# A change to a kernel

A Trainium2 kernel in Tile for eight cores. Each change is traced through the code before it is run; then its result is given, and at the end why.

## The inputs

From the reference program:

~~~python
kernel_name = 'mk_macaron_d1_jaxref_r4_82be6f'
~~~

The reference program's inputs, by name, type and shape, before any split over the cores:

~~~text
L0_attn_x: bfloat16 [16, 1024, 256]
L0_attn_W_qkv: bfloat16 [256, 768]
L0_attn_b_qkv: bfloat16 [768]
L0_attn_W_out: bfloat16 [256, 256]
L0_attn_b_out: bfloat16 [256]
L0_ffn_slot_init: bfloat16 [64, 256]
L0_ffn_w1: bfloat16 [512, 128]
L0_ffn_b1: bfloat16 [128]
L0_ffn_w2: bfloat16 [128, 64]
L0_ffn_b2: bfloat16 [64]
L0_ffn_tau: bfloat16 [1]
L0_ffn_Wih: bfloat16 [768, 256]
L0_ffn_Whh: bfloat16 [768, 256]
L0_ffn_bih: bfloat16 [768]
L0_ffn_bhh: bfloat16 [768]
L0_ffn_wq: bfloat16 [256, 64]
L0_ffn_bq: bfloat16 [64]
L0_ffn_wk: bfloat16 [256, 64]
L0_ffn_bk: bfloat16 [64]
L0_ffn_wv: bfloat16 [256, 256]
L0_ffn_bv: bfloat16 [256]
L0_ffn_ln_g: bfloat16 [256]
L0_ffn_ln_b: bfloat16 [256]
L0_ffn_wvp: bfloat16 [256, 256]
L0_ffn_bvp: bfloat16 [256]
L0_ffn_wo: bfloat16 [256, 256]
L0_ffn_bo: bfloat16 [256]
~~~

## The kernel

This version passes the check below. Parts that the changes do not touch are left out, as marked.

~~~python
# ... lines 1 to 3 stand in the diff
from concourse.libnrt import PhysicalAddress, logical_to_physical_core_id
from concourse.replica_groups import get_dma_mask_from_physical
F32 = mybir.dt.float32
BF = mybir.dt.bfloat16
I32 = mybir.dt.int32
AF = mybir.ActivationFunctionType
OP = mybir.AluOpType
AX = mybir.AxisListType
NT = 8
D = 256
EPS = 1e-5
PE, PEH, HELD = "pe", "peh", "held"
# ... lines 16 to 18 left out
CHUNKS = (((0, 4), (4, 4)), ((0, 4), (4, 2), (6, 2)))
# ... lines 20 to 22 left out
def bc(ap, n):
    return ap.unsqueeze(len(ap.shape)).to_broadcast(list(ap.shape) + [n])
class K:
    def __init__(self, tc, ins, outs, pools):
        self.tc, self.nc, self.out = tc, tc.nc, outs[0]
        self.ins = {k: v[tuple(slice(None) for _ in v.shape)] for k, v in ins.items()}
        self.__dict__.update(pools)
# ... lines 30 to 35 stand in the diff
        self.cost = 0
        self.banks = "msoss"
        self.last_gelu = None
        self.after = None
        self.last_pe = None
        self.order = mybir.DependencyInfo(mybir.DependencyClass.NoSync, mybir.DependencyReason.DATA)
    def P(self, shape, dt=F32, bank=None):
        if self.wide and bank:
            which = bank
        elif self.wide:
            which = self.banks[self.rr % len(self.banks)]
            self.rr += 1
        else:
            which = "m"
        full = {"m": 512, "o": 512, "s": 1024}[which]
        pool = {"m": self.pm, "o": self.po, "s": self.ps}[which]
        n = 1
        for s in shape[1:]:
            n *= s
        if dt == BF:
            t = pool.tile([128, 2 * full], BF, name="p" + which, tag="p" + which)
        else:
            t = pool.tile([128, full], F32, name="p" + which, tag="p" + which)
        ap = t[0:shape[0], 0:n]
        if len(shape) == 3:
            ap = ap.rearrange("p (a b) -> p a b", b=shape[2])
        elif len(shape) == 4:
            ap = ap.rearrange("p (a b c) -> p a b c", b=shape[2], c=shape[3])
        return ap
    def gap(self, n):
        if not self.wide:
            for _ in range(n):
                yield
    def copy(self, out, in_, eng=None):
        if eng is None:
            eng = "v"
            if self.wide:
                self.ev_rr += 1
                eng = "av"[self.ev_rr % 2]
        if eng == "a":
            self.nc.scalar.copy(out, in_)
        else:
            self.nc.vector.tensor_copy(out, in_)
    def chain(self, m):
# ... lines 80 to 82 left out
        if self.last_pe is not None:
            self.tc.add_manual_dep(m.ins, self.last_pe.ins.name, self.order, reason="program order")
        self.last_pe = m
    def tr(self, out, in_, ident):
        self.cost += 115
        self.chain(self.nc.tensor.transpose(out, in_, ident))
    def mm(self, out, lhsT, rhs, start, stop, skip=False):
        n = 1
        for d in rhs.shape[1:]:
            n *= d
        self.cost += max(n * 0.84, 56) + 4
        m = self.nc.tensor.matmul(out, lhsT, rhs, start=start, stop=stop, skip_group_check=skip)
        if self.hold is not None:
            self.tc.add_manual_dep(m.ins, self.hold.ins.name, self.order, reason="preparation comes second")
        self.chain(m)
        self.last_mm = m
    def load(self):
        nc, ins, c = self.nc, self.ins, self.const
        I = lambda n: ins["L0_ffn_" + n]
# ... lines 102 to 105 left out
        self.id = c.tile([128, 128], BF, name="id")
# ... lines 107 to 157 left out
        self.bvc = col("bvc", I("bv"), 2, s)
        self.bc_ = col("lbc", I("ln_b"), 2, s)
        self.bvpc = col("bvpc", I("bvp"), 2, s)
# ... lines 161 to 168 left out
    def prep_early(self):
        nc, c = self.nc, self.const
        self.ones = c.tile([128, 128], BF, name="ones")
# ... lines 172 to 192 left out
    def prep_tau(self):
        nc, c = self.nc, self.const
        ta = c.tile([128, 1], F32, name="ta")
        nt = c.tile([128, 1], F32, name="nt")
        m = nc.vector.tensor_scalar(nt[:], self.tau[:], -1.0, None, OP.mult)
        self.tc.add_manual_dep(m.ins, self.last_stats.ins.name, self.order, reason="not ahead of the layer norm")
# ... lines 199 to 204 left out
    def prep_slots(self):
# ... lines 206 to 210 left out
        nc.gpsimd.tensor_tensor(bs[:, 0:4], self.bihc[:, 0:4], self.bhhc[:, 0:4], OP.add)
        nc.gpsimd.tensor_scalar(bs[:, 4:6], self.bhhc[:, 4:6], 0.5, None, OP.mult)
        nc.gpsimd.tensor_copy(self.gh[:, 4:6, :], bc(self.bihc[:, 4:6], 64))
        p = self.P([128, 6, 64])
        for j in range(6):
            cs = slice(j * 128, (j + 1) * 128)
            for k in range(2):
                self.mm(p[:, j, :], self.whhT[:, k, cs], self.ST[:, k, :], k == 0, k == 1)
# ... lines 219 to 222 left out
    def prep_out(self):
        nc, c = self.nc, self.const
        self.bqkf = c.tile([64, 2], F32, name="bqkf")
        nc.gpsimd.tensor_copy(self.bqkf[:], self.bqk[:])
        w2o = c.tile([128, 2, 256], BF, name="w2o")
        M = c.tile([128, 2, 256], BF, name="M")
        gf = c.tile([128, 2], F32, name="gf")
        nc.gpsimd.tensor_copy(gf[:], self.gc[:])
        p = self.P([128, 2, 256])
        for j in range(2):
            for k in range(2):
                self.mm(p[:, j, :], self.wvpT[:, k, j * 128:(j + 1) * 128], self.wo[:, k, :], k == 0, k == 1)
        self.copy(w2o[:], p, "a")
# ... lines 236 to 242 stand in the diff
        p = self.P([128, 2, 256])
        for j in range(2):
            for k in range(2):
                self.mm(p[:, j, :], cen[:, 0 if j == k else 1, :], M[:, k, :], k == 0, k == 1)
        self.IM = c.tile([128, 2, 512], BF, name="IM")
        nc.gpsimd.memset(self.IM[:, :, 0:256], 0.0)
# ... lines 249 to 258 stand in the diff
        nc.gpsimd.tensor_copy(self.WV[:, :, 0:256], self.wv[:])
        p = self.P([128, 2, 256])
        for j in range(2):
            for k in range(2):
                self.mm(p[:, j, :], self.wvT[:, k, j * 128:(j + 1) * 128], self.IM[:, k, 256:512], k == 0, k == 1)
        self.copy(self.WV[:, :, 256:512], p, "a")
# ... lines 265 to 278 stand in the diff
        w2o, rep = self.w2o, self.rep
        p = self.P([64, 256])
        for k in range(2):
            self.mm(p, rep[:, k, :], w2o[:, k, :], k == 0, False)
# ... lines 283 to 289 stand in the diff
        self.mask = c.tile([128, 2], F32, name="mask")
        v = self.idf[:].rearrange("p (r a e) -> p a r e", a=2, e=16)
        for a in range(2):
            nc.vector.tensor_reduce(self.mask[:, a:a + 1], v[:, a], AX.XY, OP.add)
# ... lines 294 to 301 left out
        nc.gpsimd.tensor_copy(bva[:], bc(self.bvac[:], 128))
        p = self.P([128, 256])
        for k in range(2):
            self.mm(p, bva[:, k, :], self.wout[:, k, :], k == 0, False)
        self.mm(p, self.ones[0:1, :], self.boutr[:], False, True)
        self.bor2 = c.tile([128, 256], F32, name="bor2")
        self.copy(self.bor2[:], p, "a")
        yield
    def ln(self, x, n0, n1, xn, ctx):
        nc, w = self.nc, self.work
        k = n1 - n0
        st = w.tile([128, k, 6], F32, name="st6x")
# ... lines 314 to 320 stand in the diff
                yield
        r = self.rsqrt(mv[:, :, 1], [128, k])
        yield
        if self.wide:
            nb = w.tile([128, k], F32, name="nb")
            nc.vector.scalar_tensor_tensor(nb[:], mv[:, :, 0], -1.0, r[:], OP.mult, OP.mult)
        for i in range(k):
            if self.wide and i % 4 == 1:
                nc.scalar.activation(xn[:, n0 + i, :], x[:, n0 + i, :], AF.Identity, bias=nb[:, i:i + 1],
                                     scale=r[:, i:i + 1])
            else:
                nc.vector.tensor_scalar(xn[:, n0 + i, :], x[:, n0 + i, :], mv[:, i, 0:1], r[:, i:i + 1],
# ... lines 333 to 338 stand in the diff
        v = w.tile(shape, F32, name="rv")
        y = w.tile(shape, F32, name="ry")
        t = w.tile(shape, F32, name="rt")
        nc.vector.tensor_scalar(v[:], var, EPS, None, OP.add)
        nc.vector.tensor_scalar(y[:].bitcast(I32), v[:].bitcast(I32), -0.5, float(0x5F1FFFF9), OP.mult, OP.add)
        kk, cc = self.KK, self.CC
# ... lines 345 to 347 left out
        nc.vector.scalar_tensor_tensor(y[:], t[:], cc, y[:], OP.subtract, OP.mult)
        nc.vector.scalar_tensor_tensor(u[:], t[:], cc, u[:], OP.subtract, OP.mult)
        nc.vector.scalar_tensor_tensor(t[:], y[:], 0.5 * kk ** 3, u[:], OP.mult, OP.mult)
        nc.vector.scalar_tensor_tensor(y[:], t[:], 1.5 * kk, y[:], OP.subtract, OP.mult)
        return y
    KK, CC = 0.703952253, 2.38924456
    RS = 0.5 * KK ** 3
    def rsqrt1(self, var):
        nc, w = self.nc, self.work
        v, y, t, z, u = [w.tile([64, 1], F32, name=n) for n in ("r1v", "r1y", "r1t", "r1z", "r1u")]
        nc.vector.tensor_scalar(v[:], var, EPS, None, OP.add)
        nc.vector.tensor_scalar(y[:].bitcast(I32), v[:].bitcast(I32), -0.5, float(0x5F1FFFF9), OP.mult, OP.add)
        nc.vector.scalar_tensor_tensor(t[:], y[:], v[:], y[:], OP.mult, OP.mult)
        nc.vector.scalar_tensor_tensor(z[:], t[:], self.CC, y[:], OP.subtract, OP.mult)
# ... lines 362 to 372 stand in the diff
        for i in order:
            for c_ in range(2):
                self.last_tr8 = nc.tensor.transpose(p[c_][:, i, :], src[:, n0 + i, c_ * 128:(c_ + 1) * 128], self.id[:])
        for c_ in range(2):
            self.copy(dst[:, c_, :], p[c_].rearrange("p a b -> p (a b)"), engs[c_])
    def ln_psum(self, p, n0, xn):
# ... lines 379 to 388 left out
        order = [x for j in range(h) for x in (j, h + j)]
        for i in order:
            if i >= h:
                nc.scalar.activation(xn[:, n0 + i, :], p[i], AF.Identity, bias=nb[:, i:i + 1], scale=r[:, i:i + 1])
            else:
                self.last_xn = nc.vector.tensor_scalar(xn[:, n0 + i, :], p[i], mv[:, i, 0:1], r[:, i:i + 1],
                                                       OP.subtract, OP.mult)
        return order
    def ffn_route(self, x, n0, n1, st, upto=NT):
        nc, w, c = self.nc, self.work, self.act
        k = n1 - n0
        if "xn" not in st:
            st["xn"] = c.tile([128, NT, D], BF, name="xn")
            st["al"] = c.tile([128, NT, 64], BF, name="al")
            st["aT"] = c.tile([64, NT, 128], BF, name="aT")
        xn, al, aT = st["xn"], st["al"], st["aT"]
        xT = w.tile([128, 2, k * 128], BF, name="xT")
        if self.wide:
            hT = w.tile([128, k * 128], BF, name="hT")
        def trans(i0):
            m = min(4, k - i0)
# ... lines 410 to 418 stand in the diff
            cols = slice(i0 * 128, (i0 + m) * 128)
            for c_ in range(2):
                self.mm(p, self.w1a[:, c_, :], xT[:, c_, cols], c_ == 0, c_ == 1)
            if self.wide:
                self.last_gelu = nc.scalar.activation(hT[:, cols], p, AF.Gelu, bias=self.hb[:])
            else:
                nc.vector.tensor_copy(self.hp[:, (n0 + i0) * 128:(n0 + i0 + m) * 128], p)
        if self.wide:
            for i0 in range(0, k, 4):
                yield from self.ln(x, n0 + i0, n0 + i0 + 4, xn, st)
                yield from trans(i0)
                hidden(i0)
            self.table(AF.Exp, self.last_gelu)
            yield "hidden"
            self.hold = self.last_mm
            for i0 in range(0, k, 4):
                yield from self.route4(hT, i0, n0 + i0, al, aT, st)
            self.hold = None
            return
        yield from self.ln(x, n0, n1, xn, st)
        for i0 in range(0, k, 4):
            yield from trans(i0)
        for i0 in range(0, k, 4):
            hidden(i0)
            yield (PE if i0 < k - 4 else None)
# ... lines 444 to 453 left out
    def route4(self, hT, i0, n0, al, aT, st, k=4):
# ... lines 455 to 464 left out
        nc.vector.tensor_tensor(d[:], pl, bc(m8[:, :, 0], 64), OP.subtract)
        e = w.tile([128, k, 64], BF, name="e")
        m = self.last_e = nc.scalar.activation(e[:], d[:], AF.Exp, scale=self.rs[:])
        if self.wide:
            tc.add_manual_dep(m.ins, self.last_gelu.ins.name, self.order, reason="one table at a time")
        sm = w.tile([128, k], F32, name="smx")
        mk = w.tile([128, k, 64], BF, name="mk")
        nc.vector.tensor_tensor(mk[:], pl, bc(m8[:, :, 7], 64), OP.is_ge)
        yield
        yield from self.gap(3)
        nc.vector.tensor_tensor(e[:], e[:], mk[:], OP.mult)
        nc.vector.tensor_reduce(sm[:], e[:], AX.X, OP.add)
        nc.vector.reciprocal(sm[:], sm[:])
        nc.vector.tensor_tensor(al[:, n0:n0 + k, :], e[:], bc(sm[:], 64), OP.mult)
        yield PE
        if self.wide:
            st["late"] = st.get("late", []) + [(n0, k)]
        else:
            self.alpha_t(al, aT, n0, k)
            yield PE
    def table(self, func, after):
# ... lines 486 to 493 stand in the diff
            self.cost += 115
            self.chain(m)
            if after is not None:
                self.tc.add_manual_dep(m.ins, after.ins.name, self.order, reason="not ahead of the slots")
# ... lines 498 to 512 stand in the diff
        self.mm(pd, self.onesf[:], self.tiny[:], True, False, True)
        for n0 in range(0, NT, 4):
            for k in (2, 0, 1):
                for n in range(n0, n0 + 4):
                    lhs = self.ones[:] if k == 2 else xn[:, n, k * 128:(k + 1) * 128]
                    self.mm(pd if k == 2 else pn[:, k, :], lhs, al[:, n, :], self.wide and n == 0 and k == 0,
                            n == NT - 1 and (k == 1 or self.wide and k == 2), True)
            if n0 == 0 and not self.wide:
                yield PEH
        yield HELD
        self.last_pn = self.last_mm
        rc = w.tile([128, 64], F32, name="rc")
        nc.vector.reciprocal(rc[:], pd)
        si = w.tile([128, 2, 64], BF, name="si")
        m = nc.vector.tensor_tensor(si[:], pn, rc[:].unsqueeze(1).to_broadcast([128, 2, 64]), OP.mult)
# ... lines 528 to 534 stand in the diff
            t = self.P([128, 6, 64])
            pz, pg = t[:, 0:4, :], t[:, 4:6, :]
            self.mm(t, self.id[:], self.gh[:], True, False, True)
        th = w.tile([128, 4, 64], F32, name="th")
        for j in range(6):
            cs = slice(j * 128, (j + 1) * 128)
            if j == 4 and self.wide:
                nc.scalar.activation(th[:], pz, AF.Tanh, scale=0.5)
            for k in range(2):
                m = self.last_gate = nc.tensor.matmul(pz[:, j, :] if j < 4 else pg[:, j - 4, :], self.wihT[:, k, cs], si[:, k, :],
                                     start=False, stop=k == 1 and (j == 5 or self.wide and j == 3),
                                     skip_group_check=True)
                self.cost += 60
                self.chain(m)
            if j == 2 and not self.wide:
                yield PEH
        if not self.wide:
            nc.scalar.activation(th[:], pz, AF.Tanh, scale=0.5)
        yield ("gated" if self.wide else HELD)
        if not self.wide:
            yield HELD
            yield HELD
        nn = w.tile([128, 2, 64], F32, name="nn")
        nc.vector.scalar_tensor_tensor(nn[:], th[:, 0:2, :], 1.0, self.hn[:], OP.add, OP.mult)
# ... lines 559 to 566 stand in the diff
        nc.vector.tensor_tensor(z[:], z[:], self.ST[:], OP.mult)
        nc.vector.tensor_scalar(oz[:], th[:, 2:4, :], -0.5, 0.5, OP.mult, OP.add)
        yield
# ... lines 570 to 576 stand in the diff
        else:
            t = self.P([64, 2, 64])
            pqk = (t[:, 0, :], t[:, 1, :])
        for j, wt in enumerate((self.wq, self.wk)):
            for k in range(2):
                m = nc.tensor.matmul(pqk[j], wt[:, k, :], sn[:, k, :], start=k == 0, stop=k == 1)
# ... lines 583 to 585 left out
        nc.vector.tensor_scalar(qk[:, 0, :], pqk[0], self.bqkf[:, 0:1], 0.125, OP.add, OP.mult)
        if tail:
            nc.scalar.activation(qk[:, 1, :], pqk[1], AF.Identity, bias=self.bqkf[:, 1:2])
        else:
            nc.vector.tensor_scalar(qk[:, 1, :], pqk[1], self.bqkf[:, 1:2], None, OP.add)
        yield PE
        vv = w.tile([64, 512], BF, name="vv")
        pv = self.P([64, 512])
        if tail:
            v0 = nc.tensor.matmul(pv, sn[:, 0, :], self.WV[:, 0, :], start=True, stop=False)
# ... lines 596 to 603 stand in the diff
        self.cost += 60
        self.chain(scores)
        if tail:
            self.tc.add_manual_dep(scores.ins, v0.ins.name, self.order, reason="beside q and k's copies")
            m = nc.tensor.matmul(pv, sn[:, 1, :], self.WV[:, 1, :], start=False, stop=False)
            self.tc.add_manual_dep(m.ins, scores.ins.name, self.order, reason="scores first")
            nc.tensor.matmul(pv, self.ones[0:1, 0:64], self.bvr[:], start=False, stop=True)
        mx = w.tile([64, 1], F32, name="mx")
        nc.vector.tensor_reduce(mx[:], ps, AX.X, OP.max, negate=True)
        ea = w.tile([64, 64], F32, name="ea")
        sa = w.tile([64, 1], F32, name="sa")
        m = nc.scalar.activation(ea[:], ps, AF.Exp, bias=mx[:], accum_out=sa[:])
# ... lines 616 to 621 stand in the diff
            yield HELD
        nc.vector.reciprocal(sa[:], sa[:])
        eb = w.tile([64, 64], BF, name="eb")
        nc.vector.tensor_scalar(eb[:], ea[:], sa[:], None, OP.mult)
        yield PE
        pt = self.P([64, 64], BF, "o" if tail else None)
        turned = nc.tensor.transpose(pt, eb[:], self.id[0:64, 0:64])
# ... lines 629 to 632 left out
        yield PE
        py = self.P([64, 512])
        m = nc.tensor.matmul(py, sn[:, 0, :], self.IM[:, 0, :], start=True, stop=False)
        self.cost += 430
        self.chain(m)
        self.tc.add_manual_dep(m.ins, scores.ins.name, self.order, reason="scores first")
        if not self.wide:
            yield PEH
        m = nc.tensor.matmul(py, sn[:, 1, :], self.IM[:, 1, :], start=False, stop=False)
        self.cost += 430
        self.chain(m)
        if tail:
            self.tc.add_manual_dep(m.ins, turned.ins.name, self.order, reason="weights first")
        self.last_py = nc.tensor.matmul(py, et[:], vv[:], start=False, stop=True)
# ... lines 647 to 650 left out
        mv = w.tile([64, 2], F32, name="mv2")
        nc.vector.bn_stats(st6[:], py[:, 0:256])
        nc.vector.bn_aggr(mv[:], st6[:])
        r = self.rsqrt1(mv[:, 1:2])
# ... lines 655 to 660 stand in the diff
        n = 0
        for j, W in enumerate(units):
            p = self.P([128, W, 256])
            act = self.wide and j % 2
            for i in range(W):
                self.mm(p[:, i, :], st["aT"][:, n + i, :], st["SV"][:], True, not act)
                if act:
                    self.mm(p[:, i, :], self.id[:], x[:, n + i, :], False, True)
            if act:
                nc.scalar.copy(out[:, n:n + W, :], p)
            else:
                nc.vector.tensor_tensor(out[:, n:n + W, :], p, x[:, n:n + W, :], OP.add)
            n += W
            yield (PE if n < NT else None)
    def ffn_first(self, x, st):
        nc = self.nc
        pp = []
        for j, bank in enumerate("ssmo"):
            t = self.P([128, 2, 256], bank=bank)
            for i in range(2):
                m = nc.tensor.matmul(t[:, i, :], self.id[:], x[:, 2 * j + i, :], start=i == 0, stop=False,
                                     skip_group_check=True)
# ... lines 683 to 692 stand in the diff
        self.copy(x[:, 0:2, :], pp[0], "v")
        self.copy(x[:, 2:4, :], pp[1], "a")
        self.tr8(xn, 0, xT[:, :, 0:512], order, "mo", "va")
    def ffn_last(self, x, st):
        nc = self.nc
        pp = []
        for j, bank in enumerate("moss"):
            t = self.P([128, 2, 256], bank=bank)
            for i in range(2):
                m = nc.tensor.matmul(t[:, i, :], self.id[:], x[:, 2 * j + i, :], start=i == 0, stop=False,
                                     skip_group_check=True)
                self.tc.add_manual_dep(m.ins, self.last_py.ins.name, self.order, reason="not ahead of the slots")
            pp.append(t)
        for n in range(NT):
            nc.tensor.matmul(pp[n // 2][:, n % 2, :], st["aT"][:, n, :], st["SV"][:], start=False, stop=n % 2 == 1,
                             skip_group_check=True)
        for n0, n1, eng in ((0, 1, "v"), (1, 2, "v"), (2, 4, "a"), (4, 6, "v"), (6, 8, "a")):
            self.copy(x[:, n0:n1, :], pp[n0 // 2][:, n0 % 2:n0 % 2 + n1 - n0, :], eng)
    def last_route(self, O, x1, x2, n0, n1, st):
        nc, w, k = self.nc, self.work, n1 - n0
        xn = st["xn"]
        h = k // 2
        p = []
        for j in range(2):
            t = self.P([128, h, 256], bank="s")
# ... lines 718 to 721 left out
        for c_ in range(2):
# ... lines 723 to 726 left out
            for i in range(k):
                m = nc.tensor.matmul(p[i], oT[:, c_, i * 128:(i + 1) * 128], self.wout[:, c_, :], start=False,
                                     stop=c_ == 1 and i % h == h - 1, skip_group_check=True)
                self.tc.add_manual_dep(m.ins, self.last_av.ins.name, self.order, reason="not ahead of the attention")
        order = self.ln_psum(p, n0, xn)
        xT = w.tile([128, 2, k * 128], BF, name="xT")
# ... lines 733 to 735 left out
        for c_ in range(2):
# ... lines 737 to 740 left out
        for i in range(k):
            m = nc.scalar.copy(x2[:, n0 + i, :], p[i])
            self.tc.add_manual_dep(m.ins, self.last_e.ins.name, self.order, reason="router first")
    def qkv(self, x1, st):
        nc, w, c = self.nc, self.work, self.act
        first = "xn2" in st
        if first:
            xn, xT = st["xn2"], st["xT2"]
        else:
            xn = c.tile([128, NT, D], BF, name="xn")
            xT = w.tile([128, 2, NT * 128], BF, name="xT")
# ... lines 752 to 754 left out
        st.update(q4=q4, k4=k4, V=V, done=set())
        nc.gpsimd.memset(V[:, :, :, 16:17], 1.0)
        def qk(c_, j, s):
            cols = slice(s * 512, s * 512 + 512)
            p = self.P([128, 512], bank="sm"[j])
            for k in range(2):
                self.mm(p, self.wqkv[:, k, j * 256 + c_ * 128:j * 256 + c_ * 128 + 128], xT[:, k, cols], k == 0, k == 1)
            if j == 1 and self.wide:
                nc.scalar.copy(k4[:, c_, s * 512:s * 512 + 128], p[:, 0:128])
                nc.scalar.copy(k4[:, c_, s * 512 + 128:s * 512 + 512], p[:, 128:512])
            elif j == 1:
                self.copy(k4[:, c_, cols], p)
            elif self.wide:
                nc.vector.tensor_scalar(q4[:, 2 * c_, cols], p, self.mask[:, 0:1], self.bqm[:, c_, 0:1], OP.mult, OP.add)
                nc.vector.tensor_scalar(q4[:, 2 * c_ + 1, cols], p, self.mask[:, 1:2], self.bqm[:, c_, 1:2], OP.mult, OP.add)
            else:
                t = w.tile([128, 512], BF, name="cq")
                nc.vector.tensor_scalar(t[:], p, self.bqcf[:, c_:c_ + 1], None, OP.add)
                for a in range(2):
                    nc.gpsimd.tensor_scalar(q4[:, 2 * c_ + a, cols], t[:], self.mask[:, a:a + 1], None, OP.mult)
            st["done"].add((c_, j, s))
        def v(n):
            p = self.P([128, 2, 16, 16])
            for i in range(2):
                for k in range(2):
                    self.mm(p[:, i], xT[:, k, (n + i) * 128:(n + i + 1) * 128], self.wqkv[:, k, 512:768], k == 0, k == 1)
            self.after = nc.vector.tensor_copy(V[:, n:n + 2, :, 0:16], p)
            st["done"].update({n, n + 1})
        def bias(n0):
            for n in range(n0, n0 + 4):
# ... lines 785 to 793 stand in the diff
            yield from tokens(4)
        qk(0, 0, 0)
        yield PE
        qk(0, 1, 0)
        yield PE
        if first:
            yield "ready"
            for n in (0, 2):
                v(n)
                yield PE
            bias(0)
            yield "values"
            yield from tokens(4)
        qk(0, 1, 1)
        yield PE
        for n in (4, 6) if first else (0, 2, 4, 6):
            v(n)
            yield PE
        if first:
            yield "rest"
        qk(1, 0, 0)
        yield PE
        for s in range(2):
            qk(1, 1, s)
            yield PE
        for c_ in range(2):
            qk(c_, 0, 1)
            yield PE
# ... lines 822 to 830 stand in the diff
                    for qt in range(n):
                        col = (qt * 4 + h) * 17
                        c0 = (h % 2) * 512 + (j * n + qt) * 128
                        m = self.last_av = nc.tensor.matmul(
                            po[:, col:col + 17], es[h // 2][:, c0:c0 + 128],
                            V[:, kt, (g // 2) * 8 + 2 * h + g % 2, :], start=kt == 0 and h == 0 and qt == 0,
                            stop=kt == 7 and h == 3 and qt == n - 1, skip_group_check=True)
                        self.chain(m)
            if kts[-1] == 7:
                v = po[:, 0:n * 68].rearrange("p (a h e) -> p a h e", h=4, e=17)
                rc = self.rcs[:, st["b"], g, t0:t0 + n, :]
                nc.vector.reciprocal(rc, v[:, :, :, 16])
# ... lines 843 to 848 stand in the diff
                po = self.po.tile([128, 512], F32, name="po", tag="po")
                need(st, (g // 2, 0, t0 // 4))
                for kt in range(0, 8, kk):
                    need(st, (g // 2, 1, kt // 4))
                    pss = [self.ps.tile([128, 1024], F32, name="ps", tag="ps") for _ in range(2)]
                    for j in range(kk):
                        for h in (2, 3, 0, 1):
                            r = 32 * h
                            c0 = (h % 2) * 512 + j * n * 128
                            m = nc.tensor.matmul(pss[h // 2][:, c0:c0 + n * 128],
                                                 k4[r:r + 32, g // 2, (kt + j) * 128:(kt + j + 1) * 128],
                                                 q4[r:r + 32, g, t0 * 128:(t0 + n) * 128], start=True, stop=True)
                            self.chain(m)
                    es = []
                    for i in range(2):
                        e = self.exps.tile([128, 1024], BF, name="e")
# ... lines 865 to 878 stand in the diff
        all_ = self.rcs[:].rearrange("p a b c d -> p (a b c d)")
        m = nc.vector.tensor_reduce(ext[:, 0:1], all_, AX.X, OP.max)
        tc.add_manual_dep(m.ins, self.last_xn.ins.name, self.order, reason="not ahead of the layer norm")
        m = nc.vector.tensor_reduce(ext[:, 1:2], all_, AX.X, OP.min)
        tc.add_manual_dep(m.ins, self.last_xn.ins.name, self.order, reason="not ahead of the layer norm")
# ... lines 884 to 887 left out
        p = self.P([128, 16], bank="o")
        self.mm(p, self.ones[:], ok[:], True, True)
# ... lines 890 to 892 left out
        with tc.collective(replica_groups=GROUPS, shared_outs=[oks[:]], sems=1) as cc:
            (recv,) = cc.sems
            cc.remote_dma_broadcast_einops(oks[:], mine[:], remote_sem=recv, repeat="R p f -> S p R f")
            cc.wait_inc(recv, 16, acquire=[oks[:]])
        return oks
    def verdict(self, oks):
        nc, c = self.nc, self.const
        tot = c.tile([128, 1], F32, name="tot")
        m = nc.vector.tensor_reduce(tot[:], oks[:], AX.XY, OP.add)
        self.tc.add_manual_dep(m.ins, self.last_sv.ins.name, self.order, reason="not ahead of the slots")
# ... lines 903 to 905 left out
    def attention_max(self, st, O):
        nc = self.nc
        q4, k4, V = st["q4"], st["k4"], st["V"]
        for t in range(NT):
            for g in range(4):
                for h in range(4):
# ... lines 912 to 922 left out
                    pt = self.pm.tile([128, 1024], BF, name="pm", tag="pm")
# ... lines 924 to 926 left out
                    po = self.po.tile([128, 512], F32, name="po", tag="po")
# ... lines 928 to 934 left out
        x, st, st2 = self.xin[b], {}, {}
# ... lines 936 to 950 left out
        for c_ in range(2):
# ... lines 952 to 965 left out
    def gather(self, res, b):
# ... lines 967 to 969 left out
        with tc.collective(replica_groups=GROUPS, shared_outs=[every[:]], sems=1) as cc:
            (recv,) = cc.sems
            cc.remote_dma_broadcast_einops(every[:], res[:].rearrange("p n d -> p (n d)"), remote_sem=recv,
                                           repeat="R p f -> S p R f")
            cc.wait_inc(recv, 16, acquire=[every[:]])
# ... lines 975 to 977 left out
    def finish(self, x, st, b):
        tc, nc = self.tc, self.nc
        every = self.every
        dst = self.out.rearrange("(r t) (p n) d -> t p r n d", t=2, n=NT)[b]
        ev = every[:].rearrange("p r (n d) -> p r n d", d=D)
        with tc.collective(replica_groups=GROUPS, shared_outs=[every[:]], sems=len(PIECES)) as cc:
            run(self.ffn_slots(st))
            self.ffn_last(x, st)
            for arm in tc.SwitchCoreId([mybir.EngineType.Pool]):
                rank = arm.logical % 8
                first = arm.logical - rank
# ... lines 989 to 991 left out
                if not rank:
                    cc.wait_entry_barrier(synchronizes=[every[:]])
                for j, (n0, n1) in enumerate(PIECES):
                    n = slice(n0, n1)
                    if rank:
                        cc.remote_dma(ev[:, rank, n, :], x[:, n, :], remote_sem=cc.sems[j], pid=root.pnc,
                                      routing_id=root.rid, dma_engine_mask=masks[rank])
                    else:
                        cc.wait_inc(cc.sems[j], sum(bin(m).count("1") for m in masks[1:]), acquire=[ev[:, :, n, :]])
        for j, (n0, n1) in enumerate(PIECES):
            n = slice(n0, n1)
            (nc.sync if j % 2 else nc.scalar).dma_start(out=dst[:, 0, n, :], in_=x[:, n, :])
            (nc.scalar if j % 2 else nc.sync).dma_start(out=dst[:, 1:8, n, :], in_=ev[:, 1:8, n, :])
# ... lines 1005 to 1007 left out
def kernel(tc, ins, outs):
    with (
        tc.sbuf_pool(name="const", bufs=1) as const,
# ... lines 1011 to 1015 left out
        tc.psum_pool(name="po", bufs=1) as po,
        tc.psum_pool(name="pm", bufs=1) as pm,
    ):
        k = K(tc, ins, outs, dict(const=const, gat=gat, act=act, work=work, exps=exps, ps=ps, po=po, pm=pm))
# ... lines 1020 to 1022 left out
        x1s = x2s = res = k.xin
        Os = [act.tile([128, NT, D], BF, name="O") for _ in range(2)]
        def ffn1(b):
            st = sts[b]
            yield from k.ffn_route(k.xin[b], 0, 8, st)
# ... lines 1028 to 1034 stand in the diff
        def post(b, n0, n1):
            yield from k.outproj(Os[b], x1s[b], x2s[b], n0, n1)
        def fin(b):
            yield from k.ffn_slots(st2s[b])
# ... lines 1039 to 1046 stand in the diff
        lanes = [[], []]
        state = [None, None]
        credit = [0.0]
        def step(i):
            while lanes[i]:
                try:
                    state[i] = next(lanes[i][0])
                    return
                except StopIteration:
                    lanes[i].pop(0)
                    state[i] = PE if lanes[i] else None
        def can(i, pe):
            if not lanes[i]:
                return False
            if pe:
                return state[i] == PEH or (state[i] == PE and state[1 - i] not in (PEH, HELD))
            return state[i] in (None, HELD)
# ... lines 1064 to 1075 left out
        def force(i):
            while state[1 - i] in (PEH, HELD) and state[i] == PE:
                step(1 - i)
            step(i)
        def need(st, *what):
            while not all(x in st["done"] for x in what):
                force(sts.index(st))
        first = ffn1(0)
        k.banks = "s"
        for y in first:
# ... lines 1086 to 1098 stand in the diff
        k.banks = "m"
        steps = k.attention(sts[0], Os[0], need, CHUNKS[0])
        for mark in ("values", "rest"):
            for _ in range(4):
                next(steps)
            for y in first:
                if y == mark:
                    break
        k.chained = True
# ... lines 1108 to 1130 stand in the diff
        k.table(AF.Gelu, k.last_exp)
        for i in range(2):
            while lanes[i]:
                step(i)
        k.tail = True
        k.banks = "s"
        k.last_route(Os[1], x1s[1], x2s[1], CHUNKS[1][-1][0], NT, st2s[1])
        oks = k.sums_safe()
# ... lines 1139 to 1145 stand in the diff
            for b in range(2):
                k.redo(b, Os[b])
~~~

## The check

Each version is built for the chip and then run in the instruction-level simulator with its race detector on. The run must end, and the outputs must be finite and agree with the reference within bounds. A version can fail by a data race, a semaphore race, a deadlock, NaN or inf, wrong values, a read of memory that it has not written, or a refusal by the build. The simulator fills memory that was never written with NaN and refuses most reads of bytes that still belong to an earlier tile. Tile gives a tile its slot at its first write; tiles of one tag take their slots in the order in which the code first writes them, while other ready work may be reordered; a deadlock over slots is found when the kernel is built. The race detector takes semaphore waits and drains, with what follows from them, as order. Queue order serves between TensorE's matmuls and transposes, except in the row-tile case below; on another engine it does not order a compute instruction's write after an earlier compute instruction's read, whatever the distance. It also counts as data races, when nothing orders them, two engines on one PSUM bank and 32-partition quadrant, reads included; two matmuls from different row tiles of one tiling mode into one bank and quadrant; and two Pool instructions in which different Q7 cores both read or both write the same 16 partitions, the cores being counted from each operand's start partition. A wait on an engine's compute instruction covers its earlier compute instructions. Most reads of SBUF or PSUM bytes last written under another tensor's name are refused, padding included.

## Change 1, to the kernel above

~~~diff
--- before.py
+++ after.py
@@ -1,3 +1,4 @@
+import functools
 import concourse.bass as bass
 import concourse.tile as tile
 from concourse import mybir
@@ -30,6 +31,7 @@
         self.wide = True
         self.tail = False
         self.hold = None
+        self.pend = []
         self.chained = False
         self.rr = 0
         self.ev_rr = 0
@@ -236,7 +238,13 @@
         for j in range(2):
             m = nc.scalar.activation(M[:, j, :], p[:, j, :], AF.Copy, scale=gf[:, j:j + 1])
             self.tc.add_manual_dep(m.ins, self.last_e.ins.name, self.order, reason="router first")
+        self.w2o, self.M = w2o, M
+        self.rep = rep = c.tile([128, 4, 64], BF, name="rep")
+        for j, t in enumerate((self.bc_, self.bvpc)):
+            nc.gpsimd.tensor_copy(rep[:, 2 * j:2 * j + 2, :], bc(t[:], 64))
         yield
+    def prep_center(self):
+        nc, c, M = self.nc, self.const, self.M
         cen = c.tile([128, 2, 128], BF, name="cen")
         nc.gpsimd.memset(cen[:, 1, :], -1.0 / 256)
         nc.gpsimd.tensor_scalar(cen[:, 0, :], self.id[:], -1.0 / 256, None, OP.add)
@@ -249,10 +257,7 @@
         for j in range(2):
             nc.gpsimd.tensor_copy(self.IM[:, j, j * 128:(j + 1) * 128], self.id[:])
         nc.scalar.mul(self.IM[:, :, 256:512], p, 0.5 * self.RS)
-        self.w2o = w2o
-        self.rep = rep = c.tile([128, 6, 64], BF, name="rep")
-        for j, t in enumerate((self.bc_, self.bvpc, self.bvc)):
-            nc.gpsimd.tensor_copy(rep[:, 2 * j:2 * j + 2, :], bc(t[:], 64))
+        yield
     def prep_values(self):
         nc, c = self.nc, self.const
         self.WV = c.tile([128, 2, 512], BF, name="WV")
@@ -265,14 +270,11 @@
         yield
     def prep_vbias(self):
         nc, c = self.nc, self.const
-        rep = self.rep
-        self.bvv = c.tile([64, 512], F32, name="bvv")
-        p = self.P([64, 512])
+        p = self.P([1, 512])
         for k in range(2):
-            self.mm(p, rep[:, 4 + k, :], self.IM[:, k, :], k == 0, k == 1)
+            self.mm(p, self.bvc[:, k:k + 1], self.IM[:, k, :], k == 0, k == 1)
         self.bvr = c.tile([1, 512], BF, name="bvr")
-        nc.scalar.copy(self.bvr[:], p[0:1, :])
-        self.copy(self.bvv[:], p, "a")
+        nc.scalar.copy(self.bvr[:], p)
         yield
     def prep_late(self):
         nc, c = self.nc, self.const
@@ -283,7 +285,8 @@
             self.mm(p, rep[:, 2 + k, :], self.wo[:, k, :], False, False)
         self.mm(p, self.ones[0:1, 0:64], self.bor[:], False, True)
         self.cc = c.tile([64, 256], F32, name="cc")
-        nc.scalar.mul(self.cc[:], p, 0.5)
+        m = nc.scalar.mul(self.cc[:], p, 0.5)
+        self.tc.add_manual_dep(m.ins, self.last_e.ins.name, self.order, reason="router first")
         yield
     def prep_attn(self):
         nc, c = self.nc, self.const
@@ -314,7 +317,7 @@
         mv = w.tile([128, k, 2], F32, name="mv")
         for i in range(k):
             m = self.last_stats = nc.vector.bn_stats(st[:, i, :], x[:, n0 + i, :])
-            if self.after is not None and not self.wide:
+            if self.after is not None and ctx.get("b") == 1:
                 self.tc.add_manual_dep(m.ins, self.after.ins.name, self.order, reason="not ahead of the attention")
             nc.vector.bn_aggr(mv[:, i, :], st[:, i, :])
             if self.wide or i % 2:
@@ -333,6 +336,7 @@
                                         OP.subtract, OP.mult)
             if i % 4 == 3 and i < k - 1:
                 yield
+        yield from self.gap(2)
         yield PE
     def rsqrt(self, var, shape):
         nc, w = self.nc, self.work
@@ -362,11 +366,12 @@
         nc.vector.scalar_tensor_tensor(u[:], z[:], v[:], z[:], OP.mult, OP.mult)
         nc.vector.scalar_tensor_tensor(y[:], u[:], 3.0 / self.KK ** 2, z[:], OP.subtract, OP.mult)
         return y
-    def tr4(self, src, n0, c_, dst, n=4):
-        p = self.P([128, n, 128], BF)
+    def tr4(self, src, n0, dst, n=4):
+        p = self.P([128, 2, n, 128], BF)
         for i in range(n):
-            self.tr(p[:, i, :], src[:, n0 + i, c_ * 128:(c_ + 1) * 128], self.id[:])
-        self.copy(dst, p.rearrange("p a b -> p (a b)"))
+            for c_ in range(2):
+                self.tr(p[:, c_, i, :], src[:, n0 + i, c_ * 128:(c_ + 1) * 128], self.id[:])
+        self.copy(dst, p.rearrange("p c a b -> p c (a b)"))
     def tr8(self, src, n0, dst, order, banks, engs):
         nc = self.nc
         p = [self.P([128, len(order), 128], BF, bank) for bank in banks]
@@ -410,9 +415,8 @@
             if self.wide:
                 self.tr8(xn, n0 + i0, xT[:, :, i0 * 128:(i0 + m) * 128], range(m), "ss", "av" if i0 == 0 else "va")
                 return
-            for c_ in range(2):
-                self.tr4(xn, n0 + i0, c_, xT[:, c_, i0 * 128:(i0 + m) * 128], m)
-                yield PE
+            self.tr4(xn, n0 + i0, xT[:, :, i0 * 128:(i0 + m) * 128], m)
+            yield PE
         def hidden(i0):
             m = min(4, k - i0)
             p = self.P([128, m * 128])
@@ -486,8 +490,8 @@
         one = self.work.tile([1, 1], F32, name="one")
         m = self.nc.scalar.activation(one[:], self.ones[0:1, 0:1], func)
         self.tc.add_manual_dep(m.ins, after.ins.name, self.order, reason="table load")
-    def alpha_t(self, al, aT, n0, n, after=None, after_copy=None):
-        p = self.P([64, n, 128], BF)
+    def alpha_t(self, al, aT, n0, n, after=None):
+        p = self.P([64, n, 128], BF, "s")
         nc = self.nc
         for i in range(n):
             m = self.last_tr = self.nc.tensor.transpose(p[:, i, :], al[:, n0 + i, :], self.id[:])
@@ -498,15 +502,14 @@
         if after is None:
             self.copy(aT[:, n0:n0 + n, :], p)
         else:
-            m = nc.scalar.copy(aT[:, n0:n0 + n, :], p)
-            self.tc.add_manual_dep(m.ins, after_copy.ins.name, self.order, reason="not ahead of the slots")
+            return aT[:, n0:n0 + n, :], p
     def ffn_slots(self, st):
         nc, w, c = self.nc, self.work, self.act
         xn, al = st["xn"], st["al"]
         tail = self.wide
         if self.wide:
             pn = self.P([128, 2, 64], bank="s")
-            pd = self.P([128, 64], bank="o" if tail else "s")
+            pd = self.P([128, 64], bank="o" if self.tail else "m")
         else:
             t = self.P([128, 3, 64])
             pn, pd = t[:, 0:2, :], t[:, 2, :]
@@ -528,7 +531,7 @@
         yield PE
         if self.wide:
             pz = self.P([128, 4, 64], bank="s")
-            pg = self.P([128, 2, 64], bank="m" if tail else "s")
+            pg = self.P([128, 2, 64], bank="s")
             self.mm(pz, self.id[:], self.gh[:, 0:4, :], True, False, True)
             self.mm(pg, self.id[:], self.gh[:, 4:6, :], True, False, True)
         else:
@@ -559,8 +562,9 @@
         nc.vector.tensor_tensor(nn[:], nn[:], pg, OP.add)
         nt = w.tile([128, 2, 64], F32, name="ntt")
         m = nc.scalar.activation(nt[:], nn[:], AF.Tanh)
+        late = []
         for n0, n in st.pop("late", []):
-            self.alpha_t(al, st["aT"], n0, n, self.last_gate, m)
+            late.append(self.alpha_t(al, st["aT"], n0, n, self.last_gate))
         z = w.tile([128, 2, 64], F32, name="z")
         oz = w.tile([128, 2, 64], F32, name="oz")
         nc.vector.tensor_scalar(z[:], th[:, 2:4, :], 0.5, 0.5, OP.mult, OP.add)
@@ -570,7 +574,10 @@
         yield from self.gap(2)
         sn = w.tile([128, 2, 64], BF, name="sn")
         nc.vector.tensor_tensor(nt[:], nt[:], oz[:], OP.mult)
-        nc.vector.tensor_tensor(sn[:], nt[:], z[:], OP.add)
+        snv = nc.vector.tensor_tensor(sn[:], nt[:], z[:], OP.add)
+        for out, p in late[:1]:
+            m = nc.vector.tensor_copy(out, p)
+            self.tc.add_manual_dep(m.ins, snv.ins.name, self.order, reason="not ahead of the slots")
         yield PE
         if tail:
             pqk = (self.P([64, 64], bank="o"), self.P([64, 64], bank="m"))
@@ -596,8 +603,9 @@
             self.tc.add_manual_dep(v0.ins, m.ins.name, self.order, reason="q and k first")
         else:
             for k in range(2):
-                self.mm(pv, sn[:, k, :], self.WV[:, k, :], k == 0, k == 1)
-            nc.vector.tensor_tensor(vv[:], pv, self.bvv[:], OP.add)
+                self.mm(pv, sn[:, k, :], self.WV[:, k, :], k == 0, False)
+            self.mm(pv, self.ones[0:1, 0:64], self.bvr[:], False, True)
+            nc.vector.tensor_copy(vv[:], pv)
         yield PE
         ps = self.P([64, 64])
         scores = self.last_scores = nc.tensor.matmul(ps, qk[:, 0, :], qk[:, 1, :], start=True, stop=True)
@@ -616,6 +624,9 @@
         if tail:
             v1 = nc.scalar.copy(vv[:], pv)
             self.tc.add_manual_dep(v1.ins, m.ins.name, self.order, reason="scores first")
+            for out, p in late[1:]:
+                m = nc.scalar.copy(out, p)
+                self.tc.add_manual_dep(m.ins, v1.ins.name, self.order, reason="not ahead of the slots")
         yield ("scored" if self.wide else HELD)
         if not self.wide:
             yield HELD
@@ -655,6 +666,7 @@
         SV = w.tile([64, 256], BF, name="SV")
         self.last_sv = nc.vector.scalar_tensor_tensor(SV[:], py[:, 256:512], r[:], self.cc[:], OP.mult, OP.add)
         st["SV"] = SV
+        yield from self.gap(3)
         yield PE
     def ffn_out(self, x, st, out, units=(2, 2, 2, 2)):
         nc = self.nc
@@ -683,10 +695,11 @@
                 self.tc.add_manual_dep(m.ins, self.last_py.ins.name, self.order, reason="not ahead of the slots")
             pp.append(t)
         for n in range(NT):
-            nc.tensor.matmul(pp[n // 2][:, n % 2, :], st["aT"][:, n, :], st["SV"][:], start=False, stop=n % 2 == 1,
-                             skip_group_check=True)
+            self.last_out = nc.tensor.matmul(pp[n // 2][:, n % 2, :], st["aT"][:, n, :], st["SV"][:], start=False,
+                                             stop=n % 2 == 1, skip_group_check=True)
         self.copy(x[:, 4:6, :], pp[2], "a")
         self.copy(x[:, 6:8, :], pp[3], "a")
+        yield "out"
         st["xn2"] = xn = self.act.tile([128, NT, D], BF, name="xn")
         st["xT2"] = xT = self.work.tile([128, 2, NT * 128], BF, name="xT")
         order = self.ln_psum([pp[i // 2][:, i % 2, :] for i in range(4)], 0, xn)
@@ -785,9 +798,8 @@
                 nc.gpsimd.tensor_tensor(x1[:, n, :], x1[:, n, :], self.bor2[:], OP.add)
         def tokens(n0):
             yield from self.ln(x1, n0, n0 + 4, xn, st)
-            for c_ in range(2):
-                self.tr4(xn, n0, c_, xT[:, c_, n0 * 128:(n0 + 4) * 128])
-                yield PE
+            self.tr4(xn, n0, xT[:, :, n0 * 128:(n0 + 4) * 128])
+            yield PE
             bias(n0)
         if not first:
             yield from tokens(0)
@@ -822,9 +834,7 @@
     def attention(self, st, O, need, chunks):
         nc, tc = self.nc, self.tc
         q4, k4, V = st["q4"], st["k4"], st["V"]
-        pend = []
-        def flush():
-            po, es, kts, g, t0, n = pend.pop(0)
+        def flush(po, es, kts, g, t0, n):
             for j, kt in enumerate(kts):
                 need(st, kt)
                 for h in range(4):
@@ -843,6 +853,7 @@
                 dst = O[:, t0:t0 + n, (g // 2) * 128:(g // 2 + 1) * 128]
                 dst = dst.rearrange("p a (h two e) -> p a h two e", two=2, e=16)[:, :, :, g % 2, :]
                 nc.vector.tensor_tensor(dst, v[:, :, :, 0:16], bc(rc, 16), OP.mult)
+            return (st["b"], t0, t0 + n) if kts[-1] == 7 and g == 3 else None
         for t0, n in chunks:
             kk = 4 // n
             for g in range(4):
@@ -865,14 +876,12 @@
                         self.last_exp = nc.scalar.activation(e[:], pss[i][:], AF.Exp)
                         es.append(e)
                         if i == 1:
-                            pend.append((po, es, range(kt, kt + kk), g, t0, n))
-                            if len(pend) > 2:
-                                flush()
+                            self.pend.append(functools.partial(flush, po, es, range(kt, kt + kk), g, t0, n))
+                            if len(self.pend) > 2:
+                                done = self.pend.pop(0)()
+                                if done:
+                                    yield done
                         yield i
-            while pend:
-                flush()
-                yield 0
-            yield (t0, t0 + n)
     def sums_safe(self):
         tc, nc, c = self.tc, self.nc, self.const
         ext = c.tile([128, 2], F32, name="ext")
@@ -1028,7 +1037,7 @@
             yield ("routed" if b == 0 else PE)
             yield from k.ffn_slots(st)
             if b == 0:
-                k.ffn_first(x1s[b], st)
+                yield from k.ffn_first(x1s[b], st)
             else:
                 yield from k.ffn_out(k.xin[b], st, x1s[b])
             yield from k.qkv(x1s[b], st)
@@ -1039,8 +1048,8 @@
             yield from k.ffn_out(x2s[b], st2s[b], res[b])
             k.gather(res[b], b)
             yield
-        def prep(part, hold=None):
-            banks, k.banks, k.hold = k.banks, "mo", hold
+        def prep(part, bank, hold=None):
+            banks, k.banks, k.hold = k.banks, bank, hold
             run(part())
             k.banks, k.hold = banks, None
         st2s = [{}, {}]
@@ -1086,13 +1095,15 @@
             if y == "hidden":
                 k.prep_tau()
             if y == "routed":
-                prep(k.prep_slots)
-                prep(k.prep_out, k.last_tr8)
-                prep(k.prep_late, k.last_mm)
-                prep(k.prep_values)
+                prep(k.prep_slots, "m")
+                prep(k.prep_out, "o", k.last_tr8)
+                prep(k.prep_late, "m", k.last_mm)
+                prep(k.prep_center, "o")
             if y == "gated":
-                prep(k.prep_vbias, k.last_pn)
-                prep(k.prep_attn, k.last_gate)
+                prep(k.prep_values, "o", k.last_pn)
+                prep(k.prep_vbias, "m", k.last_gate)
+            if y == "out":
+                prep(k.prep_attn, "m", k.last_out)
             if y == "ready":
                 break
         k.wide = False
@@ -1108,23 +1119,26 @@
         lanes[0] += [first]
         lanes[1] += [ffn1(1)]
         state[0] = PE
+        def finished(b, n0, n1):
+            if not lanes[b]:
+                state[b] = PE
+            if b == 0 or n1 < NT:
+                lanes[b].append(post(b, n0, n1))
+            if b == 0 and n1 == NT:
+                lanes[0].append(k.ffn_route(x2s[0], 0, 8, st2s[0]))
+                lanes[0].append(fin(0))
+            if b == 1 and n1 < NT:
+                lanes[1].append(k.ffn_route(x2s[1], n0, n1, st2s[1], CHUNKS[1][-1][0]))
         for b in range(2):
             while "done" not in sts[b]:
                 force(b)
             for y in steps if b == 0 else k.attention(sts[b], Os[b], need, CHUNKS[b]):
-                if not isinstance(y, tuple):
+                if isinstance(y, tuple):
+                    finished(*y)
+                else:
                     paced(y)
-                    continue
-                if not lanes[b]:
-                    state[b] = PE
-                n0, n1 = y
-                if b == 0 or n1 < NT:
-                    lanes[b].append(post(b, n0, n1))
-                if b == 0 and n1 == NT:
-                    lanes[0].append(k.ffn_route(x2s[0], 0, 8, st2s[0]))
-                    lanes[0].append(fin(0))
-                if b == 1 and n1 < NT:
-                    lanes[1].append(k.ffn_route(x2s[1], n0, n1, st2s[1], CHUNKS[1][-1][0]))
+        for part in k.pend:
+            part()
         k.wide = True
         k.chained = False
         k.banks = "msoss"
@@ -1139,7 +1153,7 @@
         k.finish(x2s[1], st2s[1], 1)
         bad = k.verdict(oks)
         k.tail = False
-        k.banks = "msoss"
+        k.banks = "s"
         flag = k.nc.values_load(bad[0:1, 0:1], min_val=0, max_val=1,
                                 skip_runtime_bounds_check_because="a comparison's result is 0 or 1")
         with tc.If(flag > 0):
~~~

### Trace

1. The hunks, in order.
 - `import functools`; `self.pend = []`.
 - `prep_out` ends after M and builds `rep` as [128,4,64]. New `prep_center` builds `cen` and `IM`.
 - `prep_vbias` uses a [1,512] PSUM tile and `bvc` columns; `bvv` is gone.
 - `cc` gains an order edge on `last_e`.
 - `ln` tests `ctx.get("b") == 1`. `gap` yields are added.
 - `tr4` does both halves in one PSUM tile.
 - `alpha_t` takes bank "s" and can return its copy for later.
 - `pd` moves to "m" outside the tail; `pg` moves to "s". The late copies move after `snv` and `v1`.
 - The non-tail `pv` gets its bias by matmul.
 - `ffn_first` becomes a generator that yields "out".
 - `pend` outlives `attention`; the driver gets `finished`. The preparations get new banks and places. `redo` runs with banks "s".

2. Does each preparation find its inputs? Order at "routed": `prep_slots`, `prep_out` (w2o, M, rep), `prep_late` (reads `self.w2o`, `self.rep`), `prep_center` (reads `self.M`, writes IM). At "gated": `prep_values` reads `self.IM`, then `prep_vbias` reads `self.IM`. `prep_late` indexes rep at k and 2+k, at most 3, inside four. `WV` and `bvr` are traced before `ffn_slots` resumes after "gated" and reaches `pv`. All written before read.

3. Is `prep_vbias` legal? lhsT is `self.bvc[:, k:k+1]`, [128,1], and rhs is `IM[:, k, :]`, [128,512] BF, giving [1,512] fp32, one bank. Its dtype is set in a left-out `col`. Its sibling `gc` is copied to an F32 `gf` before use as a scale, which suggests BF columns, but that line is not printed. The copy to `bvr` reads partition 0 and writes partition 0.

4. Non-tail `pv`: two `sn` matmuls (`k == 0`, False), then `ones[0:1,0:64]` by `bvr` with stop. K is 1 on both operands, and the output is [64,512]. It computes the same sum as the old add of `bvv`, with the bias rounded to BF. The tail already does this.

5. `tr4`: 2*4*128 = 1024 BF elements are 2048 bytes, exactly one "m" tile `[128, 2 * full]`. The four-dimensional branch of `P` gives (2, n, 128); the rearranged source [128,2,512] meets `xT[:, :, cols]`. For k = 2 it is [128,2,256]. A transpose clearing bits does no harm, since nothing accumulates there.

6. Can the slots of tag "ps" deadlock? By the eight banks, with "po" and "pm" one each and "ps" two each, three slots fit; the pool's own line is left out. The wide order is pn, pz, pg, al0, al1, pv, ps, py.
 - al0 takes pn's slot after `si`; al1 takes pz's after `th`; pv takes pg's after the add into `nn`.
 - ps takes al0's slot after the vector copy that follows `snv`. `snv` needs th, nn, ST: nothing later.
 - al1's copy follows `v1`, and `v1` follows the exp of ps. ps has al0's slot, so no cycle.
 - py needs one of ps, pv, al1, all of which end before `py` is required.
 With three slots the chain closes. In the tail the last route has k = 2 and adds one late tile, also in bank "s".

7. Banks "o" and "m" in the first pass. `prep_slots` m, `prep_out` o, `prep_late` m, `prep_center` o, then pd m, `prep_values` o, `prep_vbias` m, pqk o and m. pd waits for the `cc` copy, which waits on `last_e`, already traced. `prep_vbias` waits for `reciprocal(rc, pd)`. q and k wait for the copies of WV and bvr. No later tile is needed by an earlier one.

8. "out" in `ffn_first`: pp is "ssmo", so m and o hold pp[2] and pp[3], and both copies are traced before the yield. `prep_attn` takes m after pp[2]'s copy, and `tr8(..., "mo", ...)` takes m after bor2's copy. Its hold is `last_out`, already traced. `mask` and `bor2` are written before `qkv`. The one printed caller now says `yield from`.

9. `pend` by hand. b=0, n=4, kk=1: each kt yields twice. The first four `next` calls append kt 0 and 1, so length 2 and no flush. The next four append kt 2 and 3, flushing kt 0 and 1; V tiles 0 to 3 are done at "values". No tuple can appear in these eight calls, since it needs g == 3.
 - Middle: g=3, kt=7 of chunk (0,4) is flushed three appends later, in chunk (4,4), returning (0,0,4), and `finished` appends `post`.
 - At b=0's end two or so flushes remain; they run in b=1's attention, where the partial still holds b=0's closure of V, O and `need`. It returns (0,4,8), and `finished` uses the tuple's b. Route and fin follow.
 - Last: the leftovers run in `for part in k.pend: part()` before `last_route` reads tokens 6:8; the dropped (1,6,8) would have appended nothing.

10. Do more buffers live at once? `pend` reaches three entries, six `e` tiles, as the old `len(pend) > 2` did. Each `po` is first written in flush order, and the previous one is read by reciprocal and multiply traced just before. The one bank is handed on in order.

11. Could `k.wide = True` catch a lane half-way? The lanes are drained after it, while `ln` defines `nb` only if wide once its statistics are done, and `ffn_route` defines the `hT` that `hidden` writes only if wide at entry. (1,4,6) is now reported three groups into the last chunk of 16 groups, and gaps lengthen lanes. About 13 groups, 26 paced calls, remain, for a k=2 post and a route that also finishes tiles 0:4. `paced` is left out, so the margin cannot be counted. `ffn_slots` itself keeps `tail` local.

12. `ctx.get("b")`: every printed call passes a dict; `flush` reads `st["b"]`, so the batch dicts carry it. Only an order edge depends on it.

13. `redo` with banks "s": a single wide tile at a time in `ffn_out`, and `ffn_slots` as in step 6. Its own lines are partly unseen.

14. Weighing: no fault is established. The riskiest new access is al1's held "ps" slot, closed by al0's copy after `snv`, which frees ps's slot. What remains is unseen: the dtype of `bvc`, the count of "ps" slots and the lane margin. The forecast is a pass.

Verdict before the run: it passes the check (chance of passing: 77 in 100).

### Result

The version passed the check.

## Why change 1 passed

A near version deadlocked:

~~~text
concourse.bass_interp.DeadlockException: Deadlock detected!
Tile pm_12717 (needed by I-12720, InstMatmult from kernel.py::589) is waiting for a slot of tag 'pm' (without tag= or offset=, a tile's tag is its name) of pool 'pm' (bufs=1); all of that tag's slots are held by pm_12702.
If the tiles on a line above must be live at the same time, raise bufs= for their tag or give some of them another tag.
Core 0, ins I-12721, InstMatmult from kernel.py::589 deadlocked waiting for instruction I-12720, InstMatmult from kernel.py::589 to start in instruction I-12721
[cut]
~~~

From that version to this one:

~~~diff
--- before.py
+++ after.py
@@ -492,5 +492,5 @@
         self.tc.add_manual_dep(m.ins, after.ins.name, self.order, reason="table load")
     def alpha_t(self, al, aT, n0, n, after=None):
-        p = self.P([64, n, 128], BF)
+        p = self.P([64, n, 128], BF, "s")
         nc = self.nc
         for i in range(n):
@@ -1154,5 +1154,5 @@
         bad = k.verdict(oks)
         k.tail = False
-        k.banks = "msoss"
+        k.banks = "s"
         flag = k.nc.values_load(bad[0:1, 0:1], min_val=0, max_val=1,
                                 skip_runtime_bounds_check_because="a comparison's result is 0 or 1")
~~~

The place that could break is the second late `alpha_t` tile. `late[1:]` is copied only after `v1`, which follows the exp of `ps`; that needs `qk`, hence `pqk[1]`, fixed to bank "m". If the late tile sits in "m" (one slot), it waits for a copy that waits for the tile behind it.

In this version `P([64, n, 128], BF, "s")` keeps it out of "m", so that circle cannot form. Within "s", if that tag has three slots (its pool's line is left out), `ps` can reuse the slot that the first late tile leaves after `snv`.

The near version let `alpha_t` rotate, and gave `redo` the banks "msoss". Its message names the line of the `pqk[j]` matmul and 'pm' with bufs=1. If tiles and instructions share one counter (likely), the printed lines fit exactly: from pm_12702 as the second late tile, four transposes, the steps to `sn`, the first late copy and the "o" tile lead to pm_12717, and after the two q matmuls the two k matmuls become I-12720 and I-12721. That the rotation happened in `redo` is likely; the message does not say. Whether either edit alone suffices was not run.

The rule, from the message: a tile of a one-slot tag waits until its holder is released.

On a chip. No chip run of this version is shown, and a pass in the simulator leaves that open.

The trace in hindsight. Step 6 decided it, with step 13 carrying it to `redo`, whose lines are partly left out. Step 9 is false: "flushed three appends later". With `len(self.pend) > 2` an entry is flushed two appends after its own, as that step's own count of kt 0 to 3 shows. Step 11 inherits it: "three groups into the last chunk" should be two, and "About 13 groups, 26 paced calls" should be 14 further groups and 29 calls, counting the yield still due in the current one. The slip only understated the margin. Steps 3, 6 and 11 rested on left-out lines: the dtype of `bvc`, the "ps" pool and `paced`. The pass shows that none of the three made a fault in this build and run; it does not show their values.

To carry over. When a PSUM tile's copy is postponed behind later work, check that no tile that work needs has the same single-slot tag, in every bank rotation under which the code is called, the fallback path included.
